# Rescheduling the expert weights' low-part computation on the vector engine within the pipeline's opening trips, with its ordering against the buffer it shares with Q

A Trainium2 kernel in raw Bass, reviewed for correctness before it was run.

## The reference

~~~python
import numpy as np
import jax
import jax.numpy as jnp
def _softmax(x, axis=-1):
    return jax.nn.softmax(x, axis=axis)
def _gelu(x):
    return jax.nn.gelu(x, approximate=True)
def _silu(x):
    return jax.nn.silu(x)
def _sigmoid(x):
    return jax.nn.sigmoid(x)
def _layernorm(x, axis=-1, eps=1e-05):
    m = jnp.mean(x, axis=axis, keepdims=True)
    v = jnp.var(x, axis=axis, keepdims=True)
    return (x - m) / jnp.sqrt(v + eps)
def _scatter_add(tgt, idx, src, axis=0):
    return tgt.at[idx].add(src)
def _segment_sum(src, seg, n):
    return jax.ops.segment_sum(src, seg, n)
kernel_name = 'mk_adj_ffn_d1_adj_r2_26b363'
def setup_inputs(seed: int=0):
    np.random.seed(seed)
    _w = jnp.asarray
    def _rec_inputs():
        import jax
        import jax.numpy as jnp
        _gk = jax.random.key(seed)
        x = -0.0005207 + 1.001 * jax.random.normal(jax.random.fold_in(_gk, 1), (32, 256, 256), jnp.float32)
        _a = jax.random.bernoulli(jax.random.fold_in(_gk, 2), 0.015625, (32, 256, 256))
        adj = _a.astype(jnp.int32)
        return (x, adj)
    x, adj = _rec_inputs()
    def _L0_gnn_setup():
        import jax, jax.numpy as jnp
        import numpy as np
        NEG_INF = -1e+30
        NEG_SLOPE = 0.2
        key = jax.random.key(seed)
        k1, k2, k3, k4, k5 = jax.random.split(key, 5)
        B, N, D, H = (2, 1024, 256, 8)
        k = D // H
        return {'x': jax.random.normal(k1, (B, N, D), dtype=jnp.float32), 'A': jax.random.randint(k2, (B, N, N), 0, 2, dtype=jnp.int32), 'W_proj': jax.random.normal(k3, (D, D), dtype=jnp.float32) * (1.0 / np.sqrt(D)), 'W_att': jax.random.normal(k4, (H, 2 * k), dtype=jnp.float32) * (1.0 / np.sqrt(2 * k)), 'b_att': jax.random.normal(k5, (H,), dtype=jnp.float32) * 0.01}
    _L0_gnn_all = _L0_gnn_setup()
    _L0_gnn_in = {k: v for k, v in _L0_gnn_all.items() if k in ('W_proj', 'W_att', 'b_att')}
    del _L0_gnn_all
    def _L0_ffn_setup():
        import jax, jax.numpy as jnp
        import numpy as np
        B, C, IN_LEN, OUT_LEN, E, TOP_K, N_I = (1, 4096, 256, 256, 8, 2, 16)
        key = jax.random.key(seed)
        ks = jax.random.split(key, 8)
        w = lambda k, shape, sc=0.02: jax.random.normal(k, shape, dtype=jnp.float32) * sc
        return {'x': jax.random.normal(ks[0], (B, C, IN_LEN), dtype=jnp.float32), 'Ins_tk': jax.random.normal(ks[1], (B, N_I, OUT_LEN), dtype=jnp.float32), 'gate_w': w(ks[2], (IN_LEN, E)), 'expert_w': w(ks[3], (E, IN_LEN, OUT_LEN)), 'expert_b': jnp.zeros((E, OUT_LEN), dtype=jnp.float32), 'gamma_w': w(ks[4], (E, OUT_LEN)), 'beta_w': w(ks[5], (E, OUT_LEN, OUT_LEN)), 'rmod_w': w(ks[6], (OUT_LEN, E))}
    _L0_ffn_all = _L0_ffn_setup()
    _L0_ffn_in = {k: v for k, v in _L0_ffn_all.items() if k in ('Ins_tk', 'gate_w', 'expert_w', 'expert_b', 'gamma_w', 'beta_w', 'rmod_w')}
    del _L0_ffn_all
    return {'x': x, 'adj': adj, 'L0_gnn_W_proj': _L0_gnn_in['W_proj'], 'L0_gnn_W_att': _L0_gnn_in['W_att'], 'L0_gnn_b_att': _L0_gnn_in['b_att'], 'L0_ffn_Ins_tk': _L0_ffn_in['Ins_tk'], 'L0_ffn_gate_w': _L0_ffn_in['gate_w'], 'L0_ffn_expert_w': _L0_ffn_in['expert_w'], 'L0_ffn_expert_b': _L0_ffn_in['expert_b'], 'L0_ffn_gamma_w': _L0_ffn_in['gamma_w'], 'L0_ffn_beta_w': _L0_ffn_in['beta_w'], 'L0_ffn_rmod_w': _L0_ffn_in['rmod_w']}
def reference(x, adj, L0_gnn_W_proj, L0_gnn_W_att, L0_gnn_b_att, L0_ffn_Ins_tk, L0_ffn_gate_w, L0_ffn_expert_w, L0_ffn_expert_b, L0_ffn_gamma_w, L0_ffn_beta_w, L0_ffn_rmod_w):
    import jax
    import jax.numpy as jnp
    def _L0_gnn_ref(x, A, W_proj, W_att, b_att):
        import jax, jax.numpy as jnp
        import numpy as np
        NEG_INF = -1e+30
        NEG_SLOPE = 0.2
        B, N, _ = x.shape
        H, two_k = W_att.shape
        k = two_k // 2
        xp = jnp.einsum('bnd,do->bno', x, W_proj)
        xh = xp.reshape(B, N, H, k).transpose(0, 2, 1, 3)
        a_src = jnp.einsum('bhnk,hk->bhn', xh, W_att[:, :k])
        a_dst = jnp.einsum('bhnk,hk->bhn', xh, W_att[:, k:])
        scores = a_src[:, :, :, None] + a_dst[:, :, None, :] + b_att[None, :, None, None]
        scores = jax.nn.leaky_relu(scores, negative_slope=NEG_SLOPE)
        mask = (A > 0)[:, None, :, :]
        scores = jnp.where(mask, scores, NEG_INF)
        att = jax.nn.softmax(scores, axis=-1)
        out = jax.nn.relu(jnp.einsum('bhij,bhjk->bhik', att, xh))
        return out.transpose(0, 2, 1, 3).reshape(B, N, H * k)
    def _L0_ffn_ref(x, Ins_tk, gate_w, expert_w, expert_b, gamma_w, beta_w, rmod_w):
        import jax, jax.numpy as jnp
        import numpy as np
        B, C, IN_LEN, OUT_LEN, E, TOP_K, N_I = (1, 4096, 256, 256, 8, 2, 16)
        Bx, Cx, L = x.shape
        xf = x.reshape(-1, L)
        ins = Ins_tk[0]
        router_gamma = jnp.mean(ins @ rmod_w, axis=0)
        logits = xf @ gate_w + router_gamma
        probs = jax.nn.softmax(logits.astype(jnp.float32), axis=-1)
        rw, sel = jax.lax.top_k(probs, TOP_K)
        combine = jnp.sum(jax.nn.one_hot(sel, E, dtype=rw.dtype) * rw[..., None], axis=1)
        gam = jnp.mean(ins @ gamma_w.T, axis=0)
        bet = jnp.einsum('nh,ehd->ed', ins, beta_w) / N_I
        eo = jnp.einsum('nl,eld->end', xf, expert_w) + expert_b[:, None, :]
        mod = gam[:, None, None] * eo + bet[:, None, :]
        out = jnp.einsum('ne,end->nd', combine, mod)
        return out.reshape(Bx, Cx, OUT_LEN)
    x = x + _L0_gnn_ref(_layernorm(x, axis=-1), adj, L0_gnn_W_proj, L0_gnn_W_att, L0_gnn_b_att)
    x = x + _L0_ffn_ref(_layernorm(x, axis=-1), L0_ffn_Ins_tk, L0_ffn_gate_w, L0_ffn_expert_w, L0_ffn_expert_b, L0_ffn_gamma_w, L0_ffn_beta_w, L0_ffn_rmod_w)
    return x
_drawn_inputs = setup_inputs
def setup_inputs(seed=0):
    import zlib
    import numpy as np
    out = dict(_drawn_inputs(seed))
    spreads = {'L0_ffn_expert_b': (0.0, 0.8)}
    factors = {'L0_gnn_b_att': 22.269,
     'L0_ffn_Ins_tk': 2.781,
     'L0_ffn_gate_w': 3.451,
     'L0_ffn_expert_w': 8.0,
     'L0_ffn_gamma_w': 8.0,
     'L0_ffn_beta_w': 2.882,
     'L0_ffn_rmod_w': 6.505}
    for name, (base, spread) in spreads.items():
        noise = np.random.default_rng([zlib.crc32(name.encode()), seed]).standard_normal(out[name].shape)
        drawn = base * np.exp(spread * noise) if base else spread * noise
        out[name] = jnp.asarray(drawn.astype(out[name].dtype))
    for name, factor in factors.items():
        out[name] = (out[name] * factor).astype(out[name].dtype)
    return out
~~~

## The kernel before

This version passed the check below.

Parts that the change does not touch are left out, as marked.

~~~python
from contextlib import ExitStack
import concourse.bass as bass
from concourse import mybir
F32 = mybir.dt.float32
F32R = mybir.dt.float32r
BF16 = mybir.dt.bfloat16
I32 = mybir.dt.int32
ALU = mybir.AluOpType
ACT = mybir.ActivationFunctionType
AX = mybir.AxisListType
P = 128
EPS = 1e-5
SLOPE = 0.2
MASKED = -1e30
SENTINEL = -3e38
BOUND = 30.0
AR = 2
RING = 8
PARTS = 3
LAG = 5
FILL = 3
def program(nc, x, adj, W_proj, W_att, b_att, ins_tk, gate_w, expert_w, expert_b, gamma_t, beta_w, rmod_w, out):
    G, N, D = x.shape
    H, two_k = W_att.shape
    KH = two_k // 2
    E = gate_w.shape[1]
    NI = ins_tk.shape[1]
    T = N // P
    K = D // P
    HA = 2 * H
    X1 = KH + 1
    assert T == 2 and K == 2 and H * KH == D and D == N and E == 8 and G % 2 == 0
    row_dram = nc.dram_tensor("row_dram", [2, H * N], F32, kind="Internal").ap()
    with ExitStack() as ctx:
        def sb(name, shape, dt=F32):
            return ctx.enter_context(nc.sbuf_tensor(name, shape, dt))
        def bank(name, n=1):
            return ctx.enter_context(nc.psum_tensor(name, [P, 512] if n == 1 else [P, n, 512], F32))
        def sem(name):
            return ctx.enter_context(nc.semaphore(name))
# ... lines 41 to 60 left out
        Q = big[:, :, :, :].rearrange("p k e d -> p (k e d)").bitcast(BF16).rearrange("p (b u h i) -> p b u h i", b=2, u=T, h=H)
# ... lines 62 to 83 left out
        V = Vr[0:E, :]
# ... lines 85 to 153 left out
        names = """id_zero id_one eye16 consts w_in att_in small_in exp_in beta_in watt_prod watt_sum wp_hi wp_lo
            insm_mm insm_sb mod_mm mod_sb diag gate_hi gate_lo exp_scaled exp_hi exp_lo bet_mm v_raw v_hi v_lo v_sel v_sb
            wsq_d wsq_mm bnd_max bnd_ok flag_d x_in adj_in"""
        fast_names = """a_xn a_xT a_hi a_lo a_xp a_ev a_src a_beta a_mb a_mT a_mneg a_rT a_row
# ... lines 158 to 170 left out
        def held(eng, name, value, const=("id_one", 2)):
            if isinstance(value, int):
                eng.wait_ge(s[name], value)
            else:
# ... lines 175 to 190 left out
        def following(a):
            return None if a is None or (isinstance(a, int) and a + 1 == G) else a + 1
        block = ctx.enter_context(nc.Block())
        @block.sync
        def _(sp):
# ... lines 196 to 216 left out
            def body(par, a, b, r, c, d, f):
                if a is not None and not (isinstance(a, int) and a + 2 >= G):
                    sp.wait_ge(s["x_in"], (a + 2) * 16)
                    load_x(a + 2, (a + 2) % RING)
                if a is not None and not (isinstance(a, int) and a + 1 == G):
                    sp.wait_ge(s["adj_in"], (a + 1) * 16)
                    if not isinstance(a, int) or a >= 1:
                        sp.wait_ge(s["a_mb"], a)
                    load_adj(a + 1, 1 - par)
# ... lines 226 to 254 left out
        def _(pool):
# ... lines 256 to 295 left out
            def body(par, a, b, r, c, d, f):
                other = 1 - par
                xe_t = xe[:, :, :, :, :].rearrange("p t h c k -> p t (h c k)")
                def weighed():
                    pool.wait_ge(s["a_ev"], (b + 1) * T)
                    pool.wait_ge(s["a_beta"], b + 1)
                    if not (isinstance(b, int) and b == 0):
                        pool.wait_ge(s["b_p2"], b)
                    pool.tensor_tensor(xe[:, :, :, :, :].rearrange("p t h c k -> p (t h) c k"),
# ... lines 305 to 319 left out
                if b is not None:
                    pool.wait_ge(s["b_p0"], b + 1)
                    pool.tensor_tensor(xe_t, xe_t, xp[:, other, :, 0, :], ALU.subtract).then_inc(s["b_r"], 1)
                    if not (isinstance(b, int) and b == 0):
                        pool.wait_ge(s["b_S"], b)
                    pool.tensor_tensor(xsum[:, :, :], xh1[:, other, 0, :, 0:KH], xh1[:, other, 1, :, 0:KH], ALU.add).then_inc(s["b_sum"], 1)
# ... lines 326 to 356 left out
        def _(act):
# ... lines 358 to 366 left out
            def body(par, a, b, r, c, d, f):
                other = 1 - par
                def scaled(k, y):
# ... lines 370 to 373 left out
                    act.wait_ge(s["c_cmb"], d + 1)
                    if not (isinstance(d, int) and d == 0):
                        act.wait_ge(s["d_pool"], (d - 1) * 4 + 2 * (t + 1))
                    for i in range(2):
# ... lines 378 to 384 left out
                def part(i, ready):
                    act.wait_ge(s[ready], b + 1)
                    act.activation(xp[:, other, :, i, :], xe[:, :, :, :, :].rearrange("p t h c k -> p t (h c k)"),
                                   ACT.Copy).then_inc(s[f"b_p{i}"], 1)
                def crossings(pair):
                    if b is None:
                        return
                    if pair == 0:
                        act.wait_ge(s["abc_in"], (b + 1) * 16)
                    if not (isinstance(b, int) and b == 0):
                        act.wait_ge(s["b_q"], (b - 1) * 4 + pair + 1)
                    for h in (2 * pair, 2 * pair + 1):
                        for u in range(T):
                            ins = act.activation(tb[:, u, h, :], abc[:, other, h * N:(h + 1) * N], ACT.Identity,
                                                 bias=ab[:, other, u, H + h:H + h + 1])
                    ins.then_inc(s["b_t"], 1)
                if b is not None:
                    if not (isinstance(b, int) and b < 2):
                        act.wait_ge(s["r_t0"], (b - 1) * T)
                    act.wait_ge(s["a_src"], b + 1)
# ... lines 405 to 436 left out
                if a is not None:
                    act.wait_ge(s["a_rT"], a + 1)
                    if not (isinstance(a, int) and a == 0):
                        act.wait_ge(s["row_out"], a * 16)
                    act.activation(arow[:, :], bS[0:H, 0:N], ACT.Copy).then_inc(s["a_row"], 1)
# ... lines 442 to 453 left out
                scaled(8, 3)
                if isinstance(a, int) and a == 0:
                    expert_upper()
            with act.If(fast_path(act) == 1):
# ... lines 458 to 474 left out
                    for t in range(T):
                        act.wait_ge(s["nmx_d"], g * T + t + 1)
                        act.activation(ex[:, t, :], lg[:, t, 0:E], ACT.Exp, bias=nmx[:, t:t + 1], accum_out=exs[:, t:t + 1]).then_inc(s["ex_d"], 1)
                    act.wait_ge(s["cT_mm"], g + 1)
                    act.activation(cT[:, :, :].rearrange("e t n -> e (t n)"), pB[0:E, 0:N], ACT.Copy).then_inc(s["cT_d"], 1)
        @block.vector
        def _(dve):
            def moments(t, g, ready, rows, st, pre):
                held(dve, ready, rows)
                dve.bn_stats(st[:, t, :], x_all[:, g % RING, t, :]).then_inc(s[pre + "_stats"], 1)
            def mean_variance(g, st, m, pre):
                held(dve, pre + "_stats", (g + 1) * T)
                for t in range(T):
                    dve.bn_aggr(m[:, t, :], st[:, t, :]).then_inc(s[pre + "_mv"], 1)
            for t in range(T):
                moments(t, 0, "x_in", 16, stats, "a")
            mean_variance(0, stats, mv, "a")
            dve.wait_ge(s["w_in"], 16)
            dve.wait_ge(s["att_in"], 32)
            n = 0
            for k in range(K):
                for c in range(2):
                    if n:
                        dve.wait_ge(s["watt_sum"], n)
                    dve.tensor_tensor(wprod[:, :, :], Wp[:, k, 0:D].rearrange("p (h k) -> p h k", h=H), Watt[:, :, c, :],
                                      ALU.mult).then_inc(s["watt_prod"], 1)
                    n += 1
                    dve.wait_ge(s["watt_prod"], n)
                    dve.tensor_reduce(Wp[:, k, D + c * H:D + (c + 1) * H], wprod[:, :, :], AX.X, ALU.add).then_inc(s["watt_sum"], 1)
            dve.wait_ge(s["watt_sum"], n)
            dve.tensor_tensor(wsq[:, :, :], Wp[:, :, D:D + HA], Wp[:, :, D:D + HA], ALU.mult).then_inc(s["wsq_d"], 1)
            dve.tensor_copy(Wph[:, :, :], Wp[:, :, :]).then_inc(s["wp_hi"], 1)
            dve.wait_ge(s["wp_hi"], 1)
            dve.tensor_tensor(Wpl[:, :, :], Wp[:, :, :], Wph[:, :, :].bitcast(F32), ALU.subtract).then_inc(s["wp_lo"], 1)
            dve.wait_ge(s["wsq_mm"], 1)
            dve.tensor_reduce(bnd[:, 0:1], bX[:, 0:HA], AX.X, ALU.max).then_inc(s["bnd_max"], 1)
            dve.tensor_reduce(bnd[:, 1:2], batt[:, :], AX.X, ALU.max, apply_absolute_value=True).then_inc(s["bnd_max"], 1)
            dve.wait_ge(s["bnd_max"], 2)
            dve.tensor_scalar(bnd[:, 2:3], bnd[:, 0:1], BOUND * BOUND / D, None, ALU.is_le).then_inc(s["bnd_ok"], 1)
            dve.tensor_scalar(bnd[:, 3:4], bnd[:, 1:2], BOUND, None, ALU.is_le).then_inc(s["bnd_ok"], 1)
            dve.wait_ge(s["bnd_ok"], 2)
            dve.tensor_tensor(flag[:, :], bnd[:, 2:3], bnd[:, 3:4], ALU.mult).then_inc(s["flag_d"], 1)
            dve.wait_ge(s["small_in"], 16 * 5)
            dve.tensor_copy(gateh[:, :, :], gate[:, :, :]).then_inc(s["gate_hi"], 1)
            dve.wait_ge(s["gate_hi"], 1)
            dve.tensor_tensor(gatel[:, :, :], gate[:, :, :], gateh[:, :, :].bitcast(F32), ALU.subtract).then_inc(s["gate_lo"], 1)
            dve.wait_ge(s["insm_mm"], 1)
            dve.tensor_copy(insm[:, :], bS[:, 0:K]).then_inc(s["insm_sb"], 1)
            def modulation():
                dve.wait_ge(s["mod_mm"], 1)
                dve.tensor_copy(gam_all[:, :], bS[:, 16:16 + E]).then_inc(s["mod_sb"], 1)
                dve.tensor_copy(rgam[:, :], bS[:, 32:32 + E]).then_inc(s["mod_sb"], 1)
                dve.tensor_copy(gam_col[:, :], bS[0:E, 48:49]).then_inc(s["mod_sb"], 1)
                dve.wait_ge(s["mod_sb"], 3)
                dve.wait_ge(s["id_one"], 4)
                for k in range(K):
                    dve.tensor_scalar(insd[:, k], eye[:, :, :].unsqueeze(2).broadcast_to([P, E, 3, E]), insm[:, k:k + 1], None,
                                      ALU.mult).then_inc(s["diag"], 1)
                dve.tensor_scalar(gamd[:, :, :], ident[0:E, 0:E].unsqueeze(1).broadcast_to([E, 3, E]), gam_col[:, 0:1], None,
                                  ALU.mult).then_inc(s["diag"], 1)
            def expert_lower(half):
                es = slice(half * E // 2, (half + 1) * E // 2)
                dve.wait_ge(s["exp_hi"], half + 1)
                dve.tensor_tensor(Wel[:, :, es, :], big[:, :, es, :], Weh[:, :, es, :].bitcast(F32), ALU.subtract).then_inc(s["exp_lo"], 1)
            def v_rows():
                dve.wait_ge(s["bet_mm"], 1)
                dve.tensor_copy(Vr[:, :], bE[0][0:3 * E, 0:D]).then_inc(s["v_raw"], 1)
                dve.wait_ge(s["v_raw"], 1)
                dve.tensor_copy(Vh[:, :], Vr[:, :]).then_inc(s["v_hi"], 1)
                dve.wait_ge(s["v_hi"], 1)
                dve.tensor_tensor(Vl[:, :], Vr[:, :], Vh[:, :].bitcast(F32), ALU.subtract).then_inc(s["v_lo"], 1)
                dve.wait_ge(s["v_lo"], 1)
                dve.tensor_scalar(Vl[:, :], Vl[:, :], rowsel[:, 1:2], None, ALU.mult).then_inc(s["v_sel"], 1)
                dve.wait_ge(s["v_sel"], 1)
                dve.scalar_tensor_tensor(V3[:, :], Vh[:, :].bitcast(F32), rowsel[:, 0:1], Vl[:, :], ALU.mult, ALU.add).then_inc(s["v_sb"], 1)
            def body(par, a, b, r, c, d, f):
                other = 1 - par
                def targets(pair):
                    if b is None:
                        return
                    dve.wait_ge(s["b_t"], b * 4 + pair + 1)
                    dve.wait_ge(s["b_thr"], b + 1)
                    dve.tensor_tensor(Q[:, other, :, 2 * pair:2 * pair + 2, :], tb[:, :, 2 * pair:2 * pair + 2, :],
                                      thr[:, :, :].unsqueeze(2).broadcast_to([P, T, 2, N]), ALU.is_le).then_inc(s["b_q"], 1)
                def expert(k, half, number, before):
                    if d is None:
                        return
                    q, t = (k - 1) // T, (k - 1) % T
                    if half == 0:
                        dve.wait_ge(s["d_mm"], d * 9 + k + 1)
                        dve.wait_ge(s["d_dve"], d * 5 + before)
                    else:
                        dve.wait_ge(s["d_link"], d * 4 + number - 1)
                    dve.scalar_tensor_tensor(acc2[:, par, t, :], bE[k % 3][:, half * D:(half + 1) * D],
                                             cmb2[:, par, t, 2 * q + half:2 * q + half + 1], acc2[:, par, t, :], ALU.mult,
                                             ALU.add).then_inc(s["d_dve" if half else "d_link"], 1)
                sums = bR[:, :, 0:H * X1].rearrange("p f (h c) -> p f h c", c=2 * X1)
                def scaled_sums(t):
                    if r is None:
                        return
                    dve.wait_ge(s["r_mm"], r * T + t + 1)
                    dve.wait_ge(s["b_rho"], r + 1)
                    dve.tensor_tensor(nt[:, t].rearrange("p (f h) k -> p f h k", f=2), sums[:, :, :, 0:X1],
                                      rho[:, par, t, :].rearrange("p (f h) -> p f h", f=2).unsqueeze(3).broadcast_to([P, 2, H // 2, X1]),
                                      ALU.mult).then_inc(s["r_t0"], 1)
                def row_sums(t):
                    if r is None:
                        return
                    dve.wait_ge(s["r_t0"], r * T + t + 1)
                    dve.tensor_tensor(nn[:, t].rearrange("p (f h) k -> p f h k", f=2), sums[:, :, :, X1:2 * X1],
                                      nt[:, t].rearrange("p (f h) k -> p f h k", f=2), ALU.subtract).then_inc(s["r_n"], 1)
                def empty_rows(t):
                    if r is None:
                        return
                    dve.wait_ge(s["r_n"], r * T + t + 1)
                    dve.tensor_scalar(emp[:, t, :], nn[:, t, 0, KH:X1], 0.0, None, ALU.is_equal).then_inc(s["r_e"], 1)
                def denominators(t):
                    if r is None:
                        return
                    dve.wait_ge(s["r_e"], r * T + t + 1)
                    dve.tensor_scalar(dsum[:, t, :], nn[:, t, :, KH], emp[:, t, :], None, ALU.add).then_inc(s["r_ds"], 1)
                def row_weights(t):
                    if r is None:
                        return
                    dve.wait_ge(s["r_ds"], r * T + t + 1)
                    dve.reciprocal(rden[:, t, :], dsum[:, t, :]).then_inc(s["r_rd"], 1)
                def with_mean(t):
                    if r is None:
                        return
                    dve.wait_ge(s["r_o"], r * T + t + 1)
                    dve.wait_ge(s["b_Sb"], r + 1)
                    dve.scalar_tensor_tensor(oo[:, t, :], sbc[:, par, :], emp[:, t, :], oo[:, t, :], ALU.mult, ALU.add).then_inc(s["r_z"], 1)
                def row_out(t):
                    if r is None:
                        return
                    dve.wait_ge(s["r_z"], r * T + t + 1)
                    dve.scalar_tensor_tensor(x_all[:, r % RING, t, :], oo[:, t, :], 0.0, x_all[:, r % RING, t, :], ALU.max,
                                             ALU.add).then_inc(s["r_x1"], 1)
                def normalise(t, g, to, m, rs, pre):
                    if g is None:
                        return
                    if t == 0:
                        dve.wait_ge(s[pre + "_rstd"], g + 1)
                    dve.tensor_scalar(to[:, t, :], x_all[:, g % RING, t, :], m[:, t, 0:1], rs[:, t:t + 1], ALU.subtract,
                                      ALU.mult).then_inc(s[pre + "_xn"], 1)
                def lower(g, hi, lo, pre):
                    dve.wait_ge(s[pre + "_hi"], g + 1)
                    dve.tensor_tensor(lo.rearrange("p k t n -> p (k t n)"), bT[:, :],
                                      hi.rearrange("p k t n -> p (k t n)").bitcast(F32), ALU.subtract).then_inc(s[pre + "_lo"], 1)
                def neighbour_mask():
                    dve.wait_ge(s["adj_in"], (a + 1) * 16)
                    for t in range(T):
                        ins = dve.tensor_scalar(mb[:, t], adj_ring[:, par, t, :].rearrange("p (q u) -> p u q", u=T), 0, None, ALU.is_gt)
                    ins.then_inc(s["a_mb"], 1)
                def source_terms():
                    dve.wait_ge(s["a_ev"], (a + 1) * T)
                    dve.tensor_tensor(asrc2[:, par], ab[:, par, :, 0:H], batt[:, :].unsqueeze(1).broadcast_to([P, T, H]),
                                      ALU.add).then_inc(s["a_src"], 1)
                def base():
                    dve.wait_ge(s["d_mm"], d * 9 + 1)
                    if not (isinstance(d, int) and d <= 1):
                        dve.wait_ge(s["f_out"], (d - 1) * 16)
                    dve.tensor_tensor(acc2[:, par], bE[0][:, :].rearrange("p (t d) -> p t d", t=T), x_all[:, d % RING],
                                      ALU.add).then_inc(s["d_dve"], 1)
                def router_logits():
                    if c is None:
                        return
                    dve.wait_ge(s["c_lb"], c + 1)
                    dve.tensor_tensor(lg[:, :, 0:E], bS[:, 0:T * E].rearrange("p (t e) -> p t e", t=T),
                                      rgam[:, :].unsqueeze(1).broadcast_to([P, T, E]), ALU.add).then_inc(s["c_lg"], 1)
                def best():
                    if c is None:
                        return
                    held(dve, "c_lg", c + 1)
                    for t in range(T):
                        dve.max(m8[:, t, :], lg[:, t, 0:E]).then_inc(s["c_m8"], 1)
                def shifted():
                    if c is None:
                        return
                    dve.wait_ge(s["c_m8"], (c + 1) * T)
                    dve.tensor_tensor(lgm[:, :, :], lg[:, :, 0:E], m8[:, :, 0:1].broadcast_to([P, T, E]), ALU.subtract).then_inc(s["c_lgm"], 1)
                    dve.tensor_copy(vals[:, :, 0:2], m8[:, :, 0:2]).then_inc(s["c_vals"], 1)
                def without_best():
                    if c is None:
                        return
                    held(dve, "c_vals", c + 1)
                    for t in range(T):
                        dve.match_replace(rep[:, t, 0:14], vals[:, t, :], lg[:, t, 0:14], SENTINEL).then_inc(s["c_rep"], 1)
                def selection():
                    if c is None:
                        return
                    dve.wait_ge(s["c_rep"], (c + 1) * T)
                    dve.tensor_tensor(sel[:, :, :], rep[:, :, 0:E], lg[:, :, 0:E], ALU.not_equal).then_inc(s["c_sel"], 1)
                    dve.wait_ge(s["c_ex"], c + 1)
                    dve.tensor_reduce(exs[:, :], ex[:, :, :], AX.X, ALU.add).then_inc(s["c_sum"], 1)
                    dve.wait_ge(s["c_sel"], c + 1)
                    dve.tensor_tensor(exsel[:, :, :], ex[:, :, :], sel[:, :, :], ALU.mult).then_inc(s["c_es"], 1)
                def over_sum():
                    if c is None:
                        return
                    dve.wait_ge(s["c_sum"], c + 1)
                    dve.reciprocal(rex[:, :], exs[:, :]).then_inc(s["c_rec"], 1)
                def combine():
                    if c is None:
                        return
                    dve.wait_ge(s["c_es"], c + 1)
                    dve.wait_ge(s["c_rec"], c + 1)
                    dve.tensor_tensor(cmb2[:, other], exsel[:, :, :], rex[:, :].unsqueeze(2).broadcast_to([P, T, E]),
                                      ALU.mult).then_inc(s["c_cmb"], 1)
                def weights_upper():
                    if c is None:
                        return
                    dve.wait_ge(s["c_cmb"], c + 1)
                    dve.tensor_copy(c3[:, :, 0, :].bitcast(F32R), cmb2[:, other]).then_inc(s["c_ch"], 1)
                def weights_lower():
                    if c is None:
                        return
                    dve.wait_ge(s["c_ch"], c + 1)
                    dve.tensor_tensor(c3[:, :, 1, :], cmb2[:, other], c3[:, :, 0, :], ALU.subtract).then_inc(s["c_cl"], 1)
                    dve.tensor_copy(c3[:, :, 2, :], c3[:, :, 0, :]).then_inc(s["c_c3"], 1)
                for t in range(T):
                    normalise(t, a, xn, mv, rstd, "a")
                if b is not None:
                    dve.wait_ge(s["a_mneg"], b + 1)
                    if not (isinstance(b, int) and b == 0):
                        dve.wait_ge(s["b_q"], b * 4)
                    dve.tensor_scalar(thr[:, :, :], mtn[:, other], 1.0, SENTINEL, ALU.add, ALU.mult).then_inc(s["b_thr"], 1)
                if c is not None:
                    for t in range(T):
                        moments(t, c, "r_x1", (c + 1) * T, stats2, "c")
                if a is not None:
                    neighbour_mask()
                if isinstance(a, int) and a == 0:
                    modulation()
                if c is not None:
                    mean_variance(c, stats2, mv2, "c")
                if d is not None:
                    base()
                if a is not None:
                    lower(a, xTh[:, :, :, :], xTl[:, :, :, :], "a")
                scaled_sums(0)
                normalise(0, c, xf, mv2, rstd2, "c")
                row_sums(0)
                normalise(1, c, xf, mv2, rstd2, "c")
                empty_rows(0)
                targets(0)
                denominators(0)
                row_weights(0)
                if f is not None:
                    dve.wait_ge(s["d_pool"], (f + 1) * 4)
                    dve.wait_ge(s["d_dve"], (f + 1) * 5)
                    dve.tensor_tensor(acc2[:, other], acc2[:, other], yfold[:, other], ALU.add).then_inc(s["f_fin"], 1)
                if c is not None:
                    lower(c, fTh[:, other], fTl[:, other], "c")
                with_mean(0)
                expert(3, 0, 2, 1)
                row_out(0)
                expert(3, 1, 2, 1)
                targets(1)
                if a is not None:
                    source_terms()
                router_logits()
                expert(4, 0, 3, 1)
                best()
                expert(4, 1, 3, 1)
                shifted()
                scaled_sums(1)
                without_best()
                row_sums(1)
                selection()
                empty_rows(1)
                over_sum()
                denominators(1)
                combine()
                targets(2)
                row_weights(1)
                if following(a) is not None:
                    if a is not None:
                        held(dve, "a_xn", (a + 1) * T)
                    moments(0, following(a), "x_in", (following(a) + 1) * 16, stats, "a")
                weights_upper()
                if following(a) is not None:
                    moments(1, following(a), "x_in", (following(a) + 1) * 16, stats, "a")
                weights_lower()
                with_mean(1)
                expert(6, 0, 4, 3)
                row_out(1)
                targets(3)
                if following(a) is not None:
                    mean_variance(following(a), stats, mv, "a")
                expert(6, 1, 4, 3)
                expert(7, 0, 5, 2)
                expert(7, 1, 5, 2)
                if isinstance(a, int) and a == 0:
                    expert_lower(0)
                    expert_lower(1)
                if isinstance(a, int) and a == FILL - 1:
                    v_rows()
            with dve.If(fast_path(dve) == 1):
                iterations(dve, body, G - 2)
            with dve.Else():
                modulation()
                expert_lower(0)
                expert_lower(1)
                v_rows()
                with dve.Fori(0, G) as g:
                    dve.wait_ge(s["x_in"], (g + 1) * 16)
                    for t in range(T):
                        dve.bn_stats(stats[:, t, :], x_all[:, g, t, :]).then_inc(s["stats_d"], 1)
                    for t in range(T):
                        stats_done = dve.to_reg(g * T + t + 1)
                        dve.wait_ge(s["id_one"], 2)
                        dve.wait_ge(s["stats_d"], stats_done)
                        dve.bn_aggr(mv[:, t, :], stats[:, t, :]).then_inc(s["mv_d"], 1)
                    dve.wait_ge(s["rstd_d"], g + 1)
                    for t in range(T):
                        dve.tensor_scalar(xn[:, t, :], x_all[:, g, t, :], mv[:, t, 0:1], rstd[:, t:t + 1], ALU.subtract,
                                          ALU.mult).then_inc(s["xn_d"], 1)
                    dve.wait_ge(s["xTh_d"], g + 1)
                    dve.tensor_tensor(xTl[:, :, :, :].rearrange("p k t n -> p (k t n)"), pT[:, :],
                                      xTh[:, :, :, :].rearrange("p k t n -> p (k t n)").bitcast(F32), ALU.subtract).then_inc(s["xTl_d"], 1)
                    dve.wait_ge(s["xh_d"], (g + 1) * T)
                    for t, bk in enumerate((pA, pB)):
                        dve.tensor_tensor(asrc[:, t, :], bk[:, D:D + H], batt[:, :], ALU.add).then_inc(s["asrc_d"], 1)
                        dve.tensor_copy(adst[:, t, :], bk[:, D + H:D + HA]).then_inc(s["adst_d"], 1)
                    dve.wait_ge(s["adj_in"], (g + 1) * 16)
                    for t in range(T):
                        dve.tensor_scalar(mbias[:, t, :].rearrange("p (u q) -> p u q", u=T),
                                          adj_ring[:, g % AR, t, :].rearrange("p (q u) -> p u q", u=T), 0, None, ALU.is_gt).then_inc(s["mask1"], 1)
                    dve.wait_ge(s["mask1"], (g + 1) * T)
                    dve.tensor_scalar(mbias[:, :, :], mbias[:, :, :], -MASKED, MASKED, ALU.mult, ALU.add).then_inc(s["mask2"], 1)
                    dve.wait_ge(s["mask2"], g + 1)
                    dve.wait_ge(s["asrc_d"], (g + 1) * T)
                    for n in range(T * H):
                        t, h = n // H, n % H
                        i = dve.to_reg(g * T * H + n + 1)
                        dve.wait_ge(s["id_one"], 2)
                        dve.wait_ge(s["bc_mm"], i)
                        dve.tensor_tensor_reduce(vsc[:, :], pC[:, 0:N], mbias[:, t, :], 1.0, -3e38, ALU.add, ALU.max,
                                                 rmax[:, 0:1]).then_inc(s["vmax_d"], 1)
                        dve.wait_ge(s["vmax_d"], i)
                        dve.tensor_scalar(rmax[:, 1:2], rmax[:, 0:1], asrc[:, t, h:h + 1], None, ALU.add).then_inc(s["top1"], 1)
                        dve.tensor_scalar(vsc[:, :], vsc[:, :], asrc[:, t, h:h + 1], None, ALU.add).then_inc(s["t_d"], 1)
                        dve.wait_ge(s["top1"], i)
                        dve.scalar_tensor_tensor(rmax[:, 2:3], rmax[:, 1:2], SLOPE, rmax[:, 1:2], ALU.mult, ALU.max).then_inc(s["top2"], 1)
                        dve.wait_ge(s["t_d"], i)
                        dve.scalar_tensor_tensor(lsc[:, :], vsc[:, :], SLOPE, vsc[:, :], ALU.mult, ALU.max)
                        dve.wait_ge(s["top2"], i)
                        dve.tensor_scalar(rmax[:, 3:4], rmax[:, 2:3], -1.0, None, ALU.mult).then_inc(s["l_d"], 1)
                        dve.wait_ge(s["prob_d"], i)
                        dve.reciprocal(rrow[:, :], psum_row[:, :]).then_inc(s["rrow_d"], 1)
                        dve.wait_ge(s["rrow_d"], i)
                        dve.wait_ge(s["o_mm"], i)
                        dve.tensor_scalar(att[:, t, h * KH:(h + 1) * KH], pA[:, 0:KH], rrow[:, :], None, ALU.mult).then_inc(s["att_d"], 1)
                    dve.wait_ge(s["att_d"], (g + 1) * T * H)
                    dve.scalar_tensor_tensor(x_all[:, g], att[:, :, :], 0.0, x_all[:, g], ALU.max, ALU.add).then_inc(s["x1_d"], 1)
                with dve.Fori(0, G) as g:
                    dve.wait_ge(s["x1_d"], g + 1)
                    for t in range(T):
                        dve.bn_stats(stats[:, t, :], x_all[:, g, t, :]).then_inc(s["fstats_d"], 1)
                    for t in range(T):
                        stats_done = dve.to_reg(g * T + t + 1)
                        dve.wait_ge(s["id_one"], 2)
                        dve.wait_ge(s["fstats_d"], stats_done)
                        dve.bn_aggr(mv[:, t, :], stats[:, t, :]).then_inc(s["fmv_d"], 1)
                    dve.wait_ge(s["frstd_d"], g + 1)
                    for t in range(T):
                        dve.tensor_scalar(xn[:, t, :], x_all[:, g, t, :], mv[:, t, 0:1], rstd[:, t:t + 1], ALU.subtract,
                                          ALU.mult).then_inc(s["fxn_d"], 1)
                    dve.wait_ge(s["fxTh_d"], g + 1)
                    dve.tensor_tensor(xTl[:, :, :, :].rearrange("p k t n -> p (k t n)"), pT[:, :],
                                      xTh[:, :, :, :].rearrange("p k t n -> p (k t n)").bitcast(F32), ALU.subtract).then_inc(s["fxTl_d"], 1)
                    dve.wait_ge(s["lg_mm"], g + 1)
                    dve.wait_ge(s["consts"], 7)
                    for t in range(T):
                        dve.tensor_tensor(lg[:, t, 0:E], pA[:, t * E:(t + 1) * E], rgam[:, :], ALU.add).then_inc(s["lg_d"], 1)
# ... lines 851 to 882 left out
        def _(pe):
# ... lines 884 to 915 left out
            def body(par, a, b, r, c, d, f):
# ... lines 917 to 922 left out
                def chunk(k):
# ... lines 924 to 927 left out
                    name, count, back = freed[k]
                    if not (back and isinstance(d, int) and d == 0):
                        pe.wait_ge(s[name], (d - back) * (5 if name == "d_dve" else 4) + count)
                    if k == 0:
                        if isinstance(d, int) and d == 0:
                            pe.wait_ge(s["v_sb"], 1)
                            pe.wait_ge(s["exp_lo"], 2)
                        held(pe, "c_cTs", d + 1)
                        for t in range(T):
# ... lines 937 to 945 left out
                def neighbours(t, half):
                    if r is None:
                        return
                    if t == 0 and half == 0:
                        pe.wait_ge(s["b_q"], (r + 1) * 4)
                        pe.wait_ge(s["b_p2"], r + 1)
                    if half == 0 and not (isinstance(r, int) and r * T + t == 0):
                        pe.wait_ge(s["r_n"], r * T + t)
                    for h in range(H // 2 * half, H // 2 * (half + 1)):
# ... lines 955 to 984 left out
                def logits():
                    if not (isinstance(c, int) and c == 0):
                        pe.wait_ge(s["c_cTs"], c)
                    else:
                        pe.wait_ge(s["a_mneg"], a)
                    if isinstance(c, int) and c == 0:
                        pe.wait_ge(s["gate_lo"], 1)
                    pe.wait_ge(s["c_lo"], c + 1)
# ... lines 993 to 995 left out
                def source_rows():
                    if isinstance(a, int) and a == 0:
                        pe.wait_ge(s["mod_sb"], 3)
                    pe.wait_ge(s["a_src"], a + 1)
# ... lines 1000 to 1015 left out
                if a is not None:
                    if c is not None and not (isinstance(c, int) and c == 0):
                        pe.wait_ge(s["c_lo"], c)
                    turn(bT, a, xn, "a_xn", "a_xT")
                chunk(1)
                chunk(2)
                if a is not None:
                    pe.wait_ge(s["a_lo"], a + 1)
                    if not (isinstance(a, int) and a <= 1):
                        pe.wait_ge(s["b_Sb"], a - 1)
                    projection(0)
# ... lines 1027 to 1058 left out
                chunk(8)
                if isinstance(a, int) and a < FILL:
                    v_rows(a)
            with pe.If(fast_path(pe) == 1):
# ... lines 1063 to 1129 left out
_INS = ["x", "adj", "L0_gnn_W_proj", "L0_gnn_W_att", "L0_gnn_b_att", "L0_ffn_Ins_tk", "L0_ffn_gate_w",
        "L0_ffn_expert_w", "L0_ffn_expert_b", "L0_ffn_gamma_w", "L0_ffn_beta_w", "L0_ffn_rmod_w"]
def kernel(**inputs):
# ... lines 1133 to 1137 left out
    for name in _INS:
# ... lines 1139 to 1141 left out
        args.append(nc.dram_tensor(f"in_{name}", a.shape, mybir.dt.from_np(a.dtype), kind="ExternalInput").ap())
    out = nc.dram_tensor("out", arrays["in_x"].shape, F32, kind="ExternalOutput").ap()
# ... lines 1144 to 1147 left out
~~~

## The change

The low halves of the expert weights (`Wel`) are first needed when PE reaches `chunk(0)` for `d == 0`, several trips into the pipeline. The change takes both `expert_lower` calls off the end of trip `a == 0`, where they hold back the start of the next graph. It runs them in trip `a == 1`, after the neighbour mask. Because `Q` lives in the storage of `big`, the first `targets` call now also waits until both halves have been read.

~~~diff
--- before.py
+++ after.py
@@ -551,8 +551,10 @@
                 other = 1 - par
                 def targets(pair):
                     if b is None:
                         return
+                    if isinstance(b, int) and b == 0 and pair == 0:
+                        dve.wait_ge(s["exp_lo"], 2)
                     dve.wait_ge(s["b_t"], b * 4 + pair + 1)
                     dve.wait_ge(s["b_thr"], b + 1)
                     dve.tensor_tensor(Q[:, other, :, 2 * pair:2 * pair + 2, :], tb[:, :, 2 * pair:2 * pair + 2, :],
                                       thr[:, :, :].unsqueeze(2).broadcast_to([P, T, 2, N]), ALU.is_le).then_inc(s["b_q"], 1)
@@ -705,8 +707,11 @@
                 if a is not None:
                     neighbour_mask()
                 if isinstance(a, int) and a == 0:
                     modulation()
+                if isinstance(a, int) and a == 1:
+                    expert_lower(0)
+                    expert_lower(1)
                 if c is not None:
                     mean_variance(c, stats2, mv2, "c")
                 if d is not None:
                     base()
@@ -764,11 +769,8 @@
                     mean_variance(following(a), stats, mv, "a")
                 expert(6, 1, 4, 3)
                 expert(7, 0, 5, 2)
                 expert(7, 1, 5, 2)
-                if isinstance(a, int) and a == 0:
-                    expert_lower(0)
-                    expert_lower(1)
                 if isinstance(a, int) and a == FILL - 1:
                     v_rows()
             with dve.If(fast_path(dve) == 1):
                 iterations(dve, body, G - 2)
~~~

## The check

The check is the build for the chip, then a run in the instruction-level simulator with its race detector on. The run must end, and the outputs must be finite and agree with the reference within bounds. The ways it can end:

A. it passes
B. a data race: two accesses to the same memory (SBUF, PSUM or DRAM) that nothing orders, a PSUM bank conflict among them
C. a semaphore race: a wait that different increments can meet, or an increment or clear that is not ordered with a wait and can change what the wait sees
D. deadlock or hang: instructions wait on each other for ever, whether the build finds the cycle, the simulator stops, or the run times out
E. NaN or inf turns up in an output or on the way
F. wrong values: finite, but they differ from the reference by more than the check allows
G. a read of memory that was never written or still holds another tile's data, or an access out of bounds
H. the build refuses the kernel: no space, an operand or instruction that the hardware rules do not allow, or a check of the builder such as low-precision accumulation
I. the chip stops the program with an error

## The review, before the run

**Stage lags.** The parity indices (`b` uses `other`, `r` uses `par`, `c` uses `other`, `d` uses `par`, `f` uses `other`) and `LAG = 5` suggest b = a-1, r = a-2, c = a-3, d = a-4 and f = a-5. So `a == 1` is the trip with `b == 0`, and `d == 0` comes at trip 4. The old code already tests `a == FILL - 1` (2) and `d == 0` as Python integers. Trip 1 is therefore unrolled and the new `isinstance(a, int) and a == 1` branch is emitted exactly once.

**`big` against `Q`, the main hazard.** `Q` is a bf16 view over all of `big`: 2·2·8·256·2 B = 16 KiB per partition, equal to 2·8·256·4 B.
- The first write to `Q` is `targets(0)` with `b == 0`, in trip 1.
- `expert_lower(0)` and `expert_lower(1)` now stand in the same trip, before `base()`, `lower` and `scaled_sums(0)`. `targets(0)` follows `empty_rows(0)`, so program order is right.
- `dve.wait_ge(s["exp_lo"], 2)` makes the reads of `big` complete before the overwrite. Pairs 1 to 3 follow on the same queue.
- The producer of `Weh` also reads `big`. `expert_lower(1)` waits for `exp_hi` 2, so DVE has observed both halves before it reaches `targets`.

**Counts.** `exp_lo` receives two increments on the fast path, both from DVE. It receives two in the Else branch, which is unchanged. The waits for 2, in `targets` and in PE's `chunk(0)`, each need both. No other engine increments it in the code shown.

**Deadlock.**
- The new wait is on DVE's own increments, issued earlier in the same trip.
- `exp_hi` comes from `expert_upper()` at the end of ACT's trip 0. The old DVE code waited for it before starting trip 1, so it cannot depend on DVE's trip 1.
- The operations now ahead of that wait need `a_rstd` 2, `a_mneg` 1 and `adj_in` 32. The only visible foreign consumer of `exp_lo` is PE at `d == 0`, trip 4. No cycle closes.

**Ordering lost by the move: the place that deserves the least trust.** Three DVE operations of trip 1 used to sit behind `exp_hi`: `normalise` into `xn`, the write of `thr`, and `neighbour_mask` into `mb`.
- `xn`: PE's transposes of graph 0 must be done. `lower(0, ...)` in trip 0 waits for `a_hi` 1, which follows those transposes. Later trips rest on the same chain and have no expert wait.
- `mb`: the `thr` step waits for `a_mneg` 1 before `neighbour_mask` runs for graph 1. By its name, `a_mneg` follows the transpose of the mask. Later trips use the same order.
- `thr`: this is its first write, and its first reader is `targets` behind `b_thr`. Only a hidden alias with a setup buffer could hurt here. The declarations are omitted, so this cannot be closed completely.
- `bT` for graph 1: PE's `turn` waits for `a_xn`, which DVE raises after `lower(0)`. This is the steady-state order too.

**`Wel` and `Weh`.** `Wel` is written early in trip 1 instead of at the end of trip 0, still three trips before `chunk(0)`, and PE waits for `exp_lo` 2 directly. `Weh` is only read. The old code already needed `Wel` to hold its data from the end of trip 0, so no new lifetime overlap appears.

**Other checks.** `v_rows()` stays at the end of trip 2 with its own waits. `modulation()` stays in trip 0, so its outputs are available to the expert preparation as before. No PSUM access moves. The bodies of the moved operations are identical, so shapes, dtypes, initialisation and numerics do not change. The added wait has the same form as many existing self-waits on DVE, so the build should accept it.

Chances: A 0.93, B 0.03, C 0.005, D 0.015, E 0.002, F 0.008, G 0.004, H 0.004, I 0.002.

Forecast: A

## The result

The version passed the check.

## An earlier try

An earlier version of this change failed with a data race:

~~~text
RaceCondition: Single-core race (core 0)
WRITE(big) without proper synchronization with prior op READ(big) which is DVE instruction #45, but this WRITE is only synchronized with DVE instructions through #42.
Prior Instruction I-1723 : DVE TensorTensor wait:S[exp_hi]>=1 out=[dt.float32r@Wel_set:[[4096, 128], [2048, 2], [1, 1024]]] in=[dt.float32@big_set:[[4096, 128], [2048, 2], [1, 1024]], dt.float32@Weh_set:[[4096, 128], [2048, 2], [1, 1024]]] op=AluOpType.subtract  update:S[exp_lo]++1
Current Instruction I-1730 : DVE TensorTensor wait:S[b_thr]>=1 out=[dt.bfloat16@big_set:[[8192, 128], [2048, 2], [1, 512]]] in=[dt.bfloat16@x_all_set+20480:[[32768, 128], [2048, 2], [1, 512]], dt.bfloat16@thr_set:[[512, 128], [256, 2], [0, 2], [1, 256]]] op=AluOpType.is_le  update:S[b_q]++1
~~~

From that version to this one:

~~~diff
--- before.py
+++ after.py
@@ -546,18 +546,20 @@
                 dve.wait_ge(s["v_lo"], 1)
                 dve.tensor_scalar(Vl[:, :], Vl[:, :], rowsel[:, 1:2], None, ALU.mult).then_inc(s["v_sel"], 1)
                 dve.wait_ge(s["v_sel"], 1)
                 dve.scalar_tensor_tensor(V3[:, :], Vh[:, :].bitcast(F32), rowsel[:, 0:1], Vl[:, :], ALU.mult, ALU.add).then_inc(s["v_sb"], 1)
             def body(par, a, b, r, c, d, f):
                 other = 1 - par
                 def targets(pair):
                     if b is None:
                         return
+                    if isinstance(b, int) and b == 0 and pair == 0:
+                        dve.wait_ge(s["exp_lo"], 2)
                     dve.wait_ge(s["b_t"], b * 4 + pair + 1)
                     dve.wait_ge(s["b_thr"], b + 1)
                     dve.tensor_tensor(Q[:, other, :, 2 * pair:2 * pair + 2, :], tb[:, :, 2 * pair:2 * pair + 2, :],
                                       thr[:, :, :].unsqueeze(2).broadcast_to([P, T, 2, N]), ALU.is_le).then_inc(s["b_q"], 1)
                 def expert(k, half, number, before):
                     if d is None:
                         return
                     q, t = (k - 1) // T, (k - 1) % T
                     if half == 0:
~~~

## Which parts matter

Each of these was run through the same check:

- the change without its part at lines 555 to 555 (from `dve.wait_ge(s["b_t"], b * 4 + pair + 1)`) of the kernel before: failed with a data race ("RaceCondition: Single-core race (core 0) / WRITE(big) without proper synchronization with prior op READ(big) which is DVE instruction #45, but this WRITE is only synchronized with DVE instructions through #42. / Prior Instruction I-1723 : DVE TensorTensor wait:S[exp_hi]>=1 out=[dt.float32r@Wel_set:[[4096, 128], [2048, 2], [1, 1024]]] in=[dt.float32@big_set:[[4096, 128], [2048, 2], [1, 1024]], dt.float32@Weh_set:[[4096, 128], [2048, 2], [1, 1024]]] op=AluOpType.subtract  update:S[exp_lo]++1")
- the change without its part at lines 709 to 709 (from `if c is not None:`) of the kernel before: deadlocked ("DeadlockException: Deadlock detected! / simulate(): machine quiescent with 7 timeline(s) still parked — deadlock: /   core 0 I-1726: parked on SemWait { wait: SyncWait { sync_type: semaphore, id: 122, ant_name: Some("exp_lo"), wait_mode: sem_ge_imm, wait_value: Some(2), wait_reg: None }, receive_overhead_ns: 11 }")
- the change without its part at lines 768 to 770 (from `if isinstance(a, int) and a == 0:`) of the kernel before: failed with a data race ("RaceCondition: Single-core race (core 0) / WRITE(Wel) without proper synchronization with prior op WRITE(Wel) which is DVE instruction #40, but this WRITE is only synchronized with DVE instructions through #39. / Prior Instruction I-1715 : DVE TensorTensor wait:S[exp_hi]>=1 out=[dt.float32r@Wel_set:[[4096, 128], [2048, 2], [1, 1024]]] in=[dt.float32@big_set:[[4096, 128], [2048, 2], [1, 1024]], dt.float32@Weh_set:[[4096, 128], [2048, 2], [1, 1024]]] op=AluOpType.subtract  update:S[exp_lo]++1")

## Why

The riskiest place is the storage of `big`. `Q` is a bf16 view over it (`Q = big[:, :, :, :]...bitcast(BF16)`), and the tool text shows the clash: `expert_lower` reads `big_set` and the first `targets` writes `big_set`. Both are DVE instructions, and the code issues the reads first. The race detector does not accept that order alone. The earlier try, and the run without the line-555 part, had the same moved calls but no added wait. Both failed with `WRITE(big) without proper synchronization with prior op READ(big)`.

The message also shows why the move needed a new wait. The unsafe read is DVE instruction #45, and the write is synchronized only through #42. Take `b == 0` at `a == 1`, with `c` and the later stages still `None`. Trip 1 then runs two `normalise`, the `thr` write, two mask instructions (T = 2), `expert_lower(0)` and `expert_lower(1)`. If #45 is `expert_lower(0)`, the masks are #43 and #44, and `thr` is #42. So `dve.wait_ge(s["b_thr"], b + 1)` covers everything up to the `thr` write and stops just short of the expert reads.

Before the change, `expert_lower` stood at the end of trip 0, ahead of `thr`. The same `b_thr` wait then covered it, so the move took away an ordering that no line stated. The added `dve.wait_ge(s["exp_lo"], 2)` states it.

The value 2 is needed by arithmetic. The reported write touches bytes 0–1023 and 4096–5119 of each partition: bf16, 512 elements, at elements 0 and 2048. By the reported pattern, half 0 reads bytes 0–4095 and 8192–12287. Half 1, by its slice, reads 4096–8191 and 12288–16383. The first `targets` therefore overwrites bytes of both halves, and a wait for 1 would leave half 1 uncovered (not run). Later pairs follow on the same queue, behind that wait.

The counts need exactly one pair of calls on the fast path.
- Without the new calls (the line-709 part left out), no `expert_lower` is left on the fast path. The wait for `exp_lo` 2 stands in `targets`, and PE's stands in `chunk(0)`; in the code shown, the only remaining increments are in the Else branch. Nothing shown that runs can raise the semaphore, and the run deadlocked on `exp_lo` with value 2. The excerpt does not say which engine I-1726 belongs to.
- With the old calls kept (the line-768 part left out), `Wel` is written twice. The detector reported `WRITE(Wel)` against `WRITE(Wel)`, prior instruction #40, synchronized through #39. The same count fits: two instructions at the end of trip 0 become #40 and #41, and nothing that the repeated `expert_lower(0)` waits for covers #40.

The full change closes no wait cycle. The new wait is for increments that DVE issues earlier in the same trip, and those need `exp_hi`, for which the old code waited even sooner. PE's need for `Wel` comes later and has its own `pe.wait_ge(s["exp_lo"], 2)`.

Not settled by the text shown: the body of `expert_upper`, the exact wiring of the stage lags, and which buffers besides those in the tool messages share storage. The passing run is the only evidence for those. No run compares the timing of the two versions.

## On a chip

The pass rests on the simulator's rules, and nothing shown was run on a chip. The Trainium skill's VectorE page measures that a read directly after a write on the same engine can be stale without a semaphore. The hazard here is a write after a read, which that page does not measure, so how silicon would treat the version without the wait stays open.

## The review in hindsight

The forecast was right. The deciding step was not to stop at program order but to name the wait: "`dve.wait_ge(s["exp_lo"], 2)` makes the reads of `big` complete before the overwrite." The 16 KiB size check of `Q` against `big` supported it, and the count of two increments on each path, with the points listed under Deadlock, answered the deadlock question.

There is one real gap. The section on ordering lost by the move lists `xn`, `thr` and `mb`, but not the lost ordering that the added wait restores. In the old code, the `b_thr` wait covered the expert reads because `thr` was issued after them. In the new code `thr` is issued before them. Comparing the position of the `thr` line with the old and new call sites would have shown that the added wait is indispensable, and that its absence is a race. The doubt it left open, a hidden alias of `thr`, did not show in the run. The `big`/`Q` boundary that the earlier try broke was rightly named the main hazard.

## What to carry to other kernels

When an instruction is moved later on its engine, look for waits on the same engine's own semaphores that used to cover it only because their producer came after it. Once it stands behind that producer, the cover is gone, and on VectorE program order between two such instructions does not satisfy the race detector. For two views of one storage, work out the byte ranges to find how many reads the wait must count. Check too that a moved producer is removed from its old place and present in its new one: here one slip gave a write-write race and the other a deadlock.
